# A change to a kernel

A Trainium2 kernel in raw Bass. Each change is traced through the code before it is run; then its result is given, and at the end why.

## The inputs

From the reference program:

~~~python
kernel_name = 'mk_conv_seq_d2_conv_nchw64_r4_22c021'
~~~

The reference program's inputs, by name, type and shape:

~~~text
x: float32 [8, 16, 64, 64]
L0_conv_ln_w: float32 [16]
L0_conv_ln_b: float32 [16]
L0_conv_dw_w: float32 [16, 1, 3, 3]
L0_conv_dw_b: float32 [16]
L0_conv_eca_w1: float32 [1, 1, 3]
L0_conv_eca_w2: float32 [1, 1, 3]
L0_conv_eca_w3: float32 [1, 1, 3]
L0_conv_eca_wc: float32 [1, 3, 3]
L0_conv_wq: float32 [16, 16]
L0_conv_wk: float32 [16, 16]
L0_conv_wv: float32 [16, 16]
L0_conv_down_w: float32 [8, 1, 2, 2]
L0_conv_down_b: float32 [8]
L0_conv_sa_w: float32 [1, 16]
L0_conv_sa_b: float32 [1]
L0_conv_po_w: float32 [16, 16]
L0_conv_po_b: float32 [16]
L1_conv_w_off: float32 [27, 16, 3, 3]
L1_conv_b_off: float32 [27]
L1_conv_w: float32 [16, 16, 3, 3]
L1_conv_b: float32 [16]
L1_conv_gamma: float32 [16]
L1_conv_beta: float32 [16]
~~~

## The kernel

This version passes the check below. Parts that the changes do not touch are left out, as marked.

~~~python
from contextlib import ExitStack
import numpy as np
import concourse.bass as bass
from concourse import mybir
F32 = mybir.dt.float32
ALU = mybir.AluOpType
ACT = mybir.ActivationFunctionType
AX = mybir.AxisListType
B, C, H, W = 8, 16, 64, 64
HW = H * W
P = B * C
WS = 8
NWR = H // WS
CS = C // 2
SCALE = CS ** -0.5
SHIFT = WS // 2
HE = H + SHIFT
K1 = WS * WS
K2 = (WS // 2) ** 2
CH = 512
NCH = HW // CH
RPC = CH // W
KK = 9
OC = 3 * KK
PAIRS = B // 2
BR = 4
NR = 2 * BR + 1
# ... lines 28 to 31 left out
NA = KK * NR
PXR = 8
GR = 2
# ... lines 35 to 39 left out
UB = 3
XS = (H + 2) * (W + 2)
_WCOLS = [("wq", C), ("wk", C), ("wv", C), ("po", C), ("sa", 1), ("woff", KK * OC), ("w", KK * C),
          ("ln_w", 1), ("ln_b", 1), ("dw_b", 1), ("po_b", 1), ("dw", KK), ("down", 4), ("down_b", 1),
          ("b", 1), ("gamma", 1), ("beta", 1)]
_RCOLS = [("w1", 3), ("w2", 3), ("w3", 3), ("wc", 9), ("sa_b", 1)]
_CCOLS = [("bmask", B), ("bmod", PAIRS), ("kxadd", 1), ("wide", 7 * B), ("ident", P), ("eps_bn", 1), ("e0", 2), ("e1", 2), ("h1", B), ("ec", C), ("spread", 4 * P), ("eps_ln", 1), ("bmt", P), ("osum", P),
          ("negx", 1), ("xg", CH), ("pick", PAIRS * OC), ("jrel", NR),
# ... lines 48 to 57 left out
CFIRST = CCOL["ident"][0]
def constants():
# ... lines 60 to 64 left out
    put("ident", np.eye(P, dtype=np.float32))
# ... lines 66 to 82 left out
    put("xg", isx[:, None] * (np.arange(CH) % W)[None].astype(np.float32))
# ... lines 84 to 91 left out
def build(nc, x, wpack, rpack, boff, consts, selc, out):
    ctx = ExitStack()
    with ctx:
        def sb(name, shape, dt=F32):
            return ctx.enter_context(nc.sbuf_tensor(name, shape, dt))
        def sem(name):
            return ctx.enter_context(nc.semaphore(name))
# ... lines 99 to 108 left out
        two = sb("two", [P, 2, 2 * CH])
        rs = two[:, 0, CH:CH + P * 2].rearrange("p (h a) -> p h a", h=2)
        small = sb("small", [P, 64])
# ... lines 112 to 129 left out
        kv = cut(NWR * NWR * 2 * K2)
        x1 = cut(HW)
# ... lines 132 to 136 left out
        sxf = cut(KK * 2 * CH // 2)
# ... lines 138 to 144 left out
        cut2 = cutter("region2", 2 * 2 * KK * W + UB * 2 * NA * C)
        kb = cut2(2 * WS * 2 * (K1 + K2)).rearrange("p (u w k) -> p u w k", u=2, w=WS)
        vb = cut2(2 * WS * B * K2).rearrange("p (u w k) -> p u w k", u=2, w=WS)
        ee = cut2(2 * B * (K1 + K2)).rearrange("p (u k) -> p u k", u=2)
        pts = cut2(2 * 5 * P).rearrange("p (u t k) -> p u t k", u=2, t=5)
        v0 = cut2(2 * 2 * P).rearrange("p (u w a b c) -> p u w a b c", u=2, w=2, a=4, b=2)
# ... lines 151 to 156 stand in the diff
        wt = cut2(2 * 2 * KK * W).rearrange("p (u q k s) -> p u q k s", u=2, q=2, k=KK)
        uu = cut2(UB * 2 * NA * C).rearrange("p (u o a) -> p u o a", u=2 * UB, o=C)
        band_rows = uu[:, 2].rearrange("p o a -> p (o a)").rearrange("p (k a) -> p k a", k=KK)
        def xs_of(g):
            return (xs_soon, xs_late)[g // 2][:, g % 2 * XS:(g % 2 + 1) * XS]
        py = x0t[:, 0:H * PAIRS * KK]
        x0 = x0t[:, :]
        PS = ctx.enter_context(nc.psum_tensor("PS", [P, 8, 512], F32))
        def w_(name):
            return wr[:, WCOL[name][0]:WCOL[name][1]]
        def r_(name):
            return rp[:, RCOL[name][0]:RCOL[name][1]]
        def c_(name, parts=P):
            return cst[0:parts, CCOL[name][0]:CCOL[name][1]]
        def grid(flat, c):
            return flat.rearrange("p (r c) -> p r c", c=c)
        ident = c_("ident")
        xe3, ye3, x13, xp3 = grid(xe, HE), grid(ye, HE), grid(x1, W), grid(xp[:, :], W + 2)
        x03 = grid(x0, W)
        img4 = img.rearrange("p (k r o) -> p k r o", k=KK, o=C)
        os4 = osam.rearrange("p (r g o) -> p r g o", g=PAIRS, o=C)
# ... lines 178 to 184 stand in the diff
        def end(ap, n):
            return ap.unsqueeze(len(ap.shape)).to_broadcast(list(ap.shape) + [n])
        def done(n, per=1):
            return (n + 3) * per
        def free(n, per=1):
            return (n + 1) * per
        x_in, w_in, b_in = [sem("x_in%d" % j) for j in range(4)], sem("w_in"), sem("b_in")
        c_in, k_in = sem("c_in"), sem("k_in")
        mean_ready, wb_ready, woff_ready, pads_ready = sem("mean_ready"), sem("wb_ready"), sem("woff_ready"), sem("pads_ready")
        mu_ready, xc_ready, sq_ready, var_ready = sem("mu_ready"), sem("xc_ready"), sem("sq_ready"), sem("var_ready")
        std_ready, rstd_ready, xn_ready, ln_ready = sem("std_ready"), sem("rstd_ready"), sem("xn_ready"), sem("ln_ready")
        ext_ready = sem("ext_ready")
# ... lines 197 to 203 stand in the diff
        kb_ready, vb_ready, s_ready, vt_ready, max_ready = sem("kb_ready"), sem("vb_ready"), sem("s_ready"), sem("vt_ready"), sem("max_ready")
        sub_ready, exp_ready, rcp_ready = sem("sub_ready"), sem("exp_ready"), sem("rcp_ready")
        vt_out, pt_ready, pt_out, o_ready = sem("vt_out"), sem("pt_ready"), sem("pt_out"), sem("o_ready")
        on_ready, ot_ready, ye_out, yext_ready = sem("on_ready"), sem("ot_ready"), sem("ye_out"), sem("yext_ready")
        yc_ready, gate_ready, sg_ready, gx_ready = sem("yc_ready"), sem("gate_ready"), sem("sg_ready"), sem("gx_ready")
# ... lines 209 to 242 left out
        def stream(eng, pair):
            def chunks(f):
                f(0, 0)
                with eng.Fori(0, (NCH - 2) // 2) as i:
                    f(2 * i + 1, 1)
                    f(2 * i + 2, 0)
                f(NCH - 1, 1)
# ... lines 250 to 255 stand in the diff
            for g in range(PAIRS):
                row = W * (g // 2) + OC * (g % 2) + KK
                eng.dma_start(px_dram[g + h * PAIRS, bass.ds(n * RPC, RPC)].rearrange("r k c -> k r c"),
                              two[row:row + KK, u, h * CH:(h + 1) * CH].rearrange("p (r c) -> p r c", c=W)).then_inc(px_stored[u], 16)
        @block.sync
        def _(sp):
            flat_x = x.rearrange("b c h w -> (b c) (h w)")
            for j, (c, d) in enumerate(XPARTS):
                if j == len(XPARTS) - 1:
                    sp.dma_start(cst[:, CFIRST:], consts[:, CFIRST:]).then_inc(k_in, 16)
                sp.dma_start(x0[:, c * CH:d * CH], flat_x[:, c * CH:d * CH]).then_inc(x_in[j], 16)
# ... lines 267 to 276 left out
            def load_px(g, y, line):
                for h in range(2):
                    sp.dma_start(px[W * h:W * (h + 1), line:line + GR, :].rearrange("p r a -> p (r a)"),
                                 px_dram[bass.ds(g + h * PAIRS, 1), bass.ds(y, GR)].rearrange("b r k c -> b (r k c)").to_broadcast([W, GR * KK * W])
# ... lines 281 to 303 left out
            with sp.Fori(0, 4) as n:
                sp.wait_ge(r_ready, n + 1)
                sp.dma_start(out.rearrange("b c h w -> (b c) (h w)")[:, bass.ds(n * 1024, 1024)],
                             z[:, bass.ds(n * 1024, 1024)]).then_inc(stored, 16)
            sp.wait_ge(stored, 64)
        @block.gpsimd
        def _(pool):
            pool.memset(small[:, 62:63], 0.0).then_inc(warm_ready, 1)
# ... lines 312 to 325 left out
            for slot, name in ((WQ, "wq"), (WK, "wk"), (WV, "wv"), (PO, "po")):
                pool.tensor_tensor(bd[:, slot, :].rearrange("p (b c) -> p b c", b=B), mid(w_(name), B), end(c_("bmask"), C), ALU.mult).then_inc(wb_ready, 1)
            pool.tensor_tensor(bd[:, SA, :].rearrange("p (b c) -> p b c", b=B), end(c_("bmask"), C),
                               w_("sa").unsqueeze(1).to_broadcast([P, B, C]), ALU.mult).then_inc(wb_ready, 1)
            def extend_columns(n):
                pool.wait_ge(ln_ready, done(n))
                pool.tensor_copy(xe3[:, RPC * n:RPC * (n + 1), W:HE], xe3[:, RPC * n:RPC * (n + 1), 0:SHIFT]).then_inc(ext_ready, 1)
            extend_columns(0)
            pool.wait_ge(ext_ready, 1)
            pool.tensor_copy(xe3[:, H:HE, :], xe3[:, 0:SHIFT, :]).then_inc(ext_ready, 1)
            for n in range(1, NCH):
                extend_columns(n)
            pool.tensor_tensor(wg[:, :, :], mid(w_("w"), PAIRS), end(c_("bmod"), KK * C), ALU.mult).then_inc(wg_ready, 1)
# ... lines 339 to 344 stand in the diff
                    pool.wait_ge(vt_ready, done(4 * i - 5))
                pool.tensor_tensor(
                    vb[:, i % 2].rearrange("p w (b k) -> p w b k", b=B),
                    kv4[:, WS * i:WS * (i + 1), 1, :].unsqueeze(2).to_broadcast([P, WS, B, K2]),
                    mid(c_("h1"), WS).unsqueeze(3).to_broadcast([P, WS, B, K2]), ALU.mult).then_inc(vb_ready, 1)
            stage_values(0)
# ... lines 351 to 359 stand in the diff
            pool.tensor_copy(ye3[:, 0:H, 0:SHIFT], ye3[:, 0:H, W:HE]).then_inc(yext_ready, 1)
            pool.sem_inc(gx_ready, 2)
            with pool.Fori(0, NCH // 2) as step:
                for u in range(2):
                    n = 2 * step + u
                    pool.wait_ge(sg_ready, done(n))
                    pool.sem_inc(pool_turn, 1)
                    pool.tensor_tensor(two[:, u, CH:], two[:, u, CH:], x1[:, bass.ds(n * CH, CH)], ALU.mult).then_inc(gx_ready, 1)
# ... lines 368 to 373 left out
            def stage(g, yc, u, h):
                pool.tensor_tensor(
                    two[:, u, :].rearrange("p (r h c) -> p r h c", h=2, c=W)[:, :, h, :],
                    xp3[:, bass.ds(RPC * yc + 1, RPC), 1:1 + W],
                    c_("bmask")[:, bass.ds(g + h * PAIRS, 1)].unsqueeze(2).to_broadcast([P, RPC, W]),
                    ALU.mult).then_inc(is_ready, 1)
            def difference(g, yc, rows_of_band):
                rows = bass.ds(RPC * yc, RPC)
                pool.tensor_tensor(
                    aw4[:, rows],
                    py4[:, rows, bass.ds(g, 1), :].rearrange("p r g k -> p (r g) k").unsqueeze(3).to_broadcast([P, RPC, KK, NR]),
                    mid(rows_of_band, RPC).unsqueeze(2).to_broadcast([P, RPC, KK, NR]), ALU.subtract).then_inc(ad_ready, 1)
            def modulate(n, g, yc):
                rows = bass.ds(RPC * yc, RPC)
                pool.wait_ge(ar_ready, done(n))
                pool.sem_inc(pool_turn, 1)
                pool.tensor_tensor(
                    aw4[:, rows], aw4[:, rows],
                    mk4[:, rows, bass.ds(g, 1), :].rearrange("p r g k -> p (r g) k").unsqueeze(3).to_broadcast([P, RPC, KK, NR]),
                    ALU.mult).then_inc(aw_ready, 1)
# ... lines 394 to 398 left out
            def tables_ahead():
                for n in range(PAIRS * STEPS):
# ... lines 401 to 405 left out
                    pool.tensor_tensor(two_rows[:, :, :, 0:2 * THIRD - KEEP], two_rows[:, :, :, 0:2 * THIRD - KEEP],
                                       two_rows[:, :, :, KEEP:2 * THIRD], ALU.add).then_inc(half_ready, 1)
                    pool.wait_ge(u_ready, 3 * n + 6)
                    pool.wait_ge(half_ready, n + 1)
                    pool.tensor_tensor(two_rows[:, :, :, 0:THIRD], two_rows[:, :, :, 0:THIRD],
                                       two_rows[:, :, :, 2 * THIRD:NA], ALU.add).then_inc(fold_ready, 1)
            def tables(p, g, band):
# ... lines 413 to 424 left out
                for yc in range(NCH):
                    difference(g, yc, c_("jabs")[:, bass.ds(band * NR, NR)])
# ... lines 427 to 430 left out
        def _(dve):
# ... lines 432 to 437 left out
            v.tensor_scalar(bd[:, MEAN, :].rearrange("p (b c) -> p b c", b=B), end(c_("bmask"), C), 1.0 / C, None, ALU.mult).then_inc(mean_ready, 1)
            def deviations(n):
                rows = slice(n * RPC, (n + 1) * RPC)
                dve.wait_ge(mu_ready, n + 1)
                v.tensor_tensor(xe3[:, rows, 0:W], x03[:, rows, :], grid(PS[:, 0, :], W), ALU.subtract).then_inc(xc_ready, 1)
# ... lines 443 to 445 left out
            def normalise(n):
                rows = xe3[:, n * RPC:(n + 1) * RPC, 0:W].rearrange("p (c r) w -> p c r w", r=2)
                dve.wait_ge(rb_ready, n + 1)
                v.tensor_tensor(rows, rows, PS[:, 2:6, 0:P].rearrange("p c (r w) -> p c r w", r=2), ALU.mult).then_inc(xn_ready, 1)
            def halve(m, taps):
                dve.wait_ge(v_out, done(2 * m + 1))
                dve.wait_ge(k_out, done(2 * m + 1))
                for tap in taps:
                    for t, src in enumerate((kw, vw)):
                        o = kv4[:, 2 * NWR * m:2 * NWR * (m + 1), t, :].rearrange("p w (r s) -> p w r s", r=4)
                        s4 = src[:, 2 * m * CH:2 * (m + 1) * CH].rearrange("p (w r a s b) -> p a b w r s", r=4, a=2, s=4, b=2)[:, tap // 2, tap % 2]
                        if tap == 0:
                            ins = v.tensor_scalar(o, s4, w_("down")[:, 0:1], w_("down_b") if t == 0 else 0.0, ALU.mult, ALU.add)
                        else:
                            dve.wait_ge(down_step, 8 * m + 2 * tap - 1 + t)
                            ins = v.scalar_tensor_tensor(o, s4, w_("down")[:, tap:tap + 1], o, ALU.mult, ALU.add)
                        ins.then_inc(down_step, 1)
# ... lines 463 to 478 left out
            def scores(n, u):
# ... lines 480 to 487 left out
                v.tensor_tensor(ee[:, u, 0:B * K1].rearrange("p (r e k) -> p r e k", e=2, k=K1), s0,
                                end(top[:, 0], K1), ALU.subtract).then_inc(sub_ready, 1)
                v.tensor_tensor(ee[:, u, B * K1:].rearrange("p (r e k) -> p r e k", e=2, k=K2), s1,
                                end(top[:, 1], K2), ALU.subtract).then_inc(sub_ready, 1)
# ... lines 492 to 494 left out
                             PS[:, 4, CS:CS + 2 * (P - 1)].rearrange("p (t k) -> p t k", t=2)[:, :, 0:P - 1:C]).then_inc(rcp_ready, 1)
            def normalise_heads(n, u):
                dve.wait_ge(rcp_ready, done(n))
                dve.wait_ge(ot_ready, free(n))
                for hd in range(2):
# ... lines 500 to 525 stand in the diff
                    scores(n, jj % 2)
                    conv_taps(which[:-1], i)
                    if n >= 2:
                        invert(n - 2, jj % 2)
                    conv_taps(which[-1:], i)
                    if n >= 2:
# ... lines 532 to 548 stand in the diff
            dve.wait_ge(eca_sum, 1)
            v.tensor_scalar(ecab[:, 4:20], PS[0:B, 6, 0:C], 1.0 / HW, None, ALU.mult).then_inc(eca_step, 1)
            dve.wait_ge(eca_step, 4)
            steps = 4
            for t in range(3):
                for j, d in enumerate((1, 2, 4)):
                    zz = ecab[:, 33 + 20 * j:33 + 20 * j + C]
                    src = ecab[:, 4 + (t - 1) * d:4 + (t - 1) * d + C]
                    wc = r_("w%d" % (j + 1))[0:B, t:t + 1]
                    if t == 0:
                        ins = v.tensor_scalar(zz, src, wc, None, ALU.mult)
                    else:
                        dve.wait_ge(eca_step, steps - 2)
                        ins = v.scalar_tensor_tensor(zz, src, wc, zz, ALU.mult, ALU.add)
                    ins.then_inc(eca_step, 1)
                    steps += 1
            for j in range(3):
                for t in range(3):
                    src = ecab[:, 32 + 20 * j + t:32 + 20 * j + t + C]
# ... lines 568 to 570 left out
                    if j == t == 0:
                        ins = v.tensor_scalar(acc, src, wc, None, ALU.mult)
                    else:
                        ins = v.scalar_tensor_tensor(acc, src, wc, acc, ALU.mult, ALU.add)
                    ins.then_inc(eca_step, 1)
# ... lines 576 to 579 left out
            for kx in range(3):
                part, e = slice(32 * kx, 32 * (kx + 1)), 2 * (kx % 2)
                v.tensor_tensor(
                    woff[part, :, 0:2 * OC].rearrange("p t (b k) -> p t b k", b=2),
                    w_("woff")[part].rearrange("p (t x k) -> p t x k", t=3, k=OC)[:, :, kx, :].unsqueeze(2).to_broadcast([32, 3, 2, OC]),
                    mid(c_("bmod")[part, e:e + 2], 3).unsqueeze(3).to_broadcast([32, 3, 2, OC]), ALU.mult).then_inc(woff_ready, 1)
            dve.wait_ge(eca_back, 1)
            v.tensor_tensor(small[:, 32:48], PS[:, 6, 32:48], c_("ec"), ALU.mult).then_inc(eca_step, 1)
            dve.wait_ge(eca_step, steps + 1)
            v.reduce_sum(small[:, 1:2], small[:, 32:48], axis=AX.X).then_inc(eca_step, 1)
            dve.wait_ge(eca_step, steps + 2)
            dve.wait_ge(yext_ready, 2)
            def attended(n, u):
                dve.wait_ge(y_used, free(n))
                v.tensor_scalar(grid(two[:, u, 0:CH], W), ye3[:, bass.ds(n * RPC, RPC), 0:W],
                                small[:, 1:2], w_("down_b"), ALU.mult, ALU.add).then_inc(yc_ready, 1)
            def residual(n):
                dve.wait_ge(po_ready, done(n))
                v.scalar_tensor_tensor(xp3[:, n * RPC + 1:(n + 1) * RPC + 1, 1:1 + W], grid(PS[:, 2 + n % 4, :], W), w_("po_b"),
                                       x03[:, n * RPC:(n + 1) * RPC, :], ALU.add, ALU.add).then_inc(xl_ready, 1)
# ... lines 600 to 605 left out
            def peak(n):
                dve.wait_ge(py_out, done(n, 2))
                v.tensor_reduce(small[:, 16 + n:17 + n], py[:, n * RPC * PAIRS * KK:(n + 1) * RPC * PAIRS * KK], AX.X, ALU.max,
                                apply_absolute_value=True).then_inc(off_part, 1)
            for n in range(NCH):
# ... lines 611 to 614 left out
                for h in range(2):
                    v.scalar_tensor_tensor(two[:, n % 2, h * CH:(h + 1) * CH], PS[:, 2 * h + n % 2, :],
                                           bcol[:, :], c_("xg"), ALU.add, ALU.add).then_inc(om_out, 1)
# ... lines 618 to 621 left out
            v.reduce_max(small[:, 10:11], small[:, 16:16 + NCH], axis=AX.X).then_inc(off_max, 1)
            dve.wait_ge(off_row, 1)
            v.reduce_max(small[0:1, 11:12], PS[0:1, 3, 0:P], axis=AX.X).then_inc(off_step, 1)
            dve.wait_ge(off_step, 1)
            v.tensor_scalar(flag[:, :], small[0:1, 11:12], float(BR), None, ALU.is_gt).then_inc(flag_ready, 1)
            def products(n, line, u):
                for t in range(3):
                    dve.wait_ge(t_ready, 3 * n + t + 5)
                    v.tensor_tensor(
                        uu[:, 2 * u:2 * u + 2, :, THIRD * t:THIRD * (t + 1)], PS[:, 2 * t:2 * t + 2, 0:THIRD * C].rearrange("p h (a o) -> p h o a", o=C),
                        aw4[:, bass.ds(line, 2), 3 * t:3 * t + 3, :].rearrange("p h k j -> p h (k j)").unsqueeze(2).to_broadcast([P, 2, C, THIRD]),
                        ALU.mult).then_inc(u_ready, 1)
            def totals(line, g):
                return os4[:, bass.ds(line, 2), bass.ds(g, 1), :].rearrange("p y g o -> p y (g o)")
            def interpolate_all():
                def add(n):
                    b = 2 * (n % UB)
                    dve.wait_ge(fold_ready, done(n))
                    v.tensor_reduce(totals(2 * (n % STEPS), n // STEPS), uu[:, b:b + 2, :, 0:KEEP], AX.X, ALU.add).then_inc(os_ready, 1)
                for n in range(PAIRS * STEPS):
# ... lines 642 to 646 left out
                    if n > 0:
                        add(n - 1)
                add(PAIRS * STEPS - 1)
            def interpolate(p, g, band):
                dve.wait_ge(aw_ready, p * NCH + NCH + LAST + 1)
                dve.sem_inc(dve_turn, 1)
                with dve.Fori(0, STEPS) as step:
# ... lines 654 to 657 left out
                    part = small[:, 16:48].rearrange("p (y o) -> p y o", y=2)
                    v.tensor_reduce(part, uu[:, 0:2], AX.X, ALU.add).then_inc(part_ready, 1)
                    dve.wait_ge(part_ready, n + 1)
                    v.tensor_tensor(totals(2 * step, g), totals(2 * step, g), part, ALU.add).then_inc(os_ready, 1)
# ... lines 662 to 667 left out
            with dve.Else():
# ... lines 669 to 671 left out
                v.tensor_tensor(py4, py4, c_("yabs").rearrange("p (r k) -> p r k", k=KK).unsqueeze(2).to_broadcast([P, H, PAIRS, KK]),
                                ALU.add).then_inc(abs_ready, 1)
# ... lines 674 to 678 left out
            with dve.Fori(0, NCH) as n:
                dve.wait_ge(z_ready, done(n))
                dve.sem_inc(dve_turn, 1)
                v.bn_stats(bns[:, bass.ds(6 * n, 6)], z[:, bass.ds(n * CH, CH)]).then_inc(stats_ready, 1)
            dve.wait_ge(stats_ready, NCH)
            v.bn_aggr(small[:, 2:4], bns).then_inc(bn_sum, 1)
            dve.wait_ge(bn_mean, 1)
            v.tensor_scalar(small[:, 4:5], PS[:, 6, 0:1], -1.0 / B, None, ALU.mult).then_inc(bn_step, 1)
            dve.wait_ge(bn_step, 1)
            v.tensor_tensor(small[:, 5:6], small[:, 2:3], small[:, 4:5], ALU.add).then_inc(bn_step, 1)
            dve.wait_ge(bn_step, 2)
            v.scalar_tensor_tensor(small[:, 9:10], small[:, 5:6], small[:, 5:6], small[:, 3:4], ALU.mult, ALU.add).then_inc(bn_sq, 1)
            dve.wait_ge(bn_std, 1)
            v.reciprocal(small[:, 6:7], small[:, 6:7]).then_inc(bn_step, 1)
            dve.wait_ge(bn_step, 3)
            v.tensor_tensor(small[:, 6:7], small[:, 6:7], w_("gamma"), ALU.mult).then_inc(bn_step, 1)
            dve.wait_ge(bn_step, 4)
            v.scalar_tensor_tensor(small[:, 7:8], small[:, 4:5], small[:, 6:7], w_("beta"), ALU.mult, ALU.add).then_inc(bn_aff, 1)
            with dve.Fori(0, 4) as n:
                dve.wait_ge(f_ready, n + 1)
                zc = z[:, bass.ds(n * 1024, 1024)]
                v.tensor_tensor(grid(zc, W), grid(zc, W), xp3[:, bass.ds(n * 16 + 1, 16), 1:1 + W], ALU.add).then_inc(r_ready, 1)
        @block.scalar
        def _(act):
# ... lines 703 to 709 left out
            for s, n in ((k_out, 2), (ln_ready, 2), (q_out, 2), (v_out, 2), (exp_ready, 2), (vt_out, 6), (pt_out, 4),
# ... lines 711 to 713 left out
            a.activation(small[:, 63:64], small[:, 62:63], ACT.Sqrt)
            def squares(n):
                act.wait_ge(xc_ready, n + 1)
                act.wait_ge(var_ready, n - 1 if n >= 2 else 0)
                a.activation(grid(two[:, n % 2, 0:CH], W), xe3[:, n * RPC:(n + 1) * RPC, 0:W], ACT.Square).then_inc(sq_ready, 1)
            def deviation(h):
                act.wait_ge(var_ready, 4 * (h + 1))
                a.activation(rs[:, h], PS[:, 1, 0:P], ACT.Sqrt, bias=c_("eps_ln")).then_inc(std_ready, 1)
            def affine(n):
                rows = xe3[:, n * RPC:(n + 1) * RPC, 0:W]
                act.wait_ge(xn_ready, n + 1)
                a.activation(rows, rows, ACT.Identity, bias=w_("ln_b"), scale=w_("ln_w")).then_inc(ln_ready, 1)
            def by_rows(n):
                for j, (dst, s) in enumerate(((kw, k_out), (vw, v_out), (qw, q_out))):
                    act.wait_ge(qkv_ready, 3 * n + j + 1)
                    a.activation(dst[:, n * CH:(n + 1) * CH].rearrange("p (j r c) -> p r j c", j=NWR, r=WS),
                                 PS[:, 6 + (3 * n + j) % 2, :].rearrange("p (r j c) -> p r j c", j=NWR, r=WS), ACT.Copy).then_inc(s, 1)
# ... lines 731 to 745 left out
            def stage_keys(i, e):
# ... lines 747 to 749 left out
                a.activation(kb[:, i % 2, :, K1 * e:K1 * (e + 1)], kw[:, i * CH:(i + 1) * CH].rearrange("p (w k) -> p w k", k=K1),
                             ACT.Copy, scale=c_("e0")[:, e:e + 1]).then_inc(kb_ready, 1)
                a.activation(kb[:, i % 2, :, 2 * K1 + K2 * e:2 * K1 + K2 * (e + 1)], kv4[:, WS * i:WS * (i + 1), 0, :],
                             ACT.Copy, scale=c_("e1")[:, e:e + 1]).then_inc(kb_ready, 1)
# ... lines 754 to 758 left out
            def values(n, u):
                act.wait_ge(vt_ready, done(n))
                act.wait_ge(o_ready, free(n))
                for h in range(2):
                    a.activation(v0[64 * h:64 * (h + 1), u, :, :, h, 0:CS],
                                 PS[64 * h:64 * (h + 1), 5, 0:P // 2].rearrange("p (w a c) -> p w a c", w=2, a=4),
                                 ACT.Copy).then_inc(vt_out, 1)
                a.activation(v1[:, u].rearrange("p w (b c) -> p (w b) c", b=B)[:, :, CS:], PS[:, 5, P // 2:3 * P // 2].rearrange("p (b c) -> p b c", c=CS),
                             ACT.Copy).then_inc(vt_out, 1)
            def exps(n, u):
                act.wait_ge(sub_ready, done(n, 2))
                a.activation(ee[:, u, :], ee[:, u, :], ACT.Exp, scale=SCALE).then_inc(exp_ready, 1)
            def probs(n, u):
# ... lines 772 to 777 stand in the diff
                for_rows = ye3[:, bass.ds(row, WS), col:col + 2 * WS] if not isinstance(row, int) else ye3[:, row:row + WS, col:col + 2 * WS]
# ... lines 779 to 797 stand in the diff
                    exps(n - 1, (n - 1) % 2)
# ... lines 799 to 814 stand in the diff
                i = step * 2
                for u in range(2):
                    n = i + u
                    act.wait_ge(gate_ready, done(n))
                    act.wait_ge(po_ready, free(n))
                    a.activation(two[:, u, CH:], PS[:, u, :], ACT.Sigmoid, bias=r_("sa_b")).then_inc(sg_ready, 1)
            def hats(n, i, loads):
                rows = px[:, GR * i:GR * (i + 1), :].rearrange("p q a -> p (q a)")
                act.wait_ge(px_in[i], 32 * loads)
                act.sem_inc(act_turn, 1)
                a.activation(rows, rows, ACT.Abs, bias=c_("negx")).then_inc(ab_ready, 1)
                act.wait_ge(t_ready, 3 * n + 1)
                act.wait_ge(ab_ready, done(n))
                a.activation(wt[:, i % 2].rearrange("p q k s -> p (q k s)"), rows, ACT.Relu, bias=1.0, scale=-1.0).then_inc(wt_ready, 1)
            def slots_out(q, slot, b, bank):
                act.wait_ge(slot_ready, done(q))
                act.sem_inc(act_turn, 1)
                a.activation(img4[:, :, bass.ds(slot, ROUNDS[b]), :].rearrange("p k r o -> p r k o"),
                             PS[:, bank, 0:KK * C * ROUNDS[b]].rearrange("p (r k o) -> p r k o", k=KK, o=C), ACT.Copy).then_inc(row_out, 1)
            def image_chunk(n, yc, u):
                act.wait_ge(im_ready, done(n))
                act.sem_inc(act_turn, 1)
                for b, k in enumerate((3, 3, 2)):
                    a.activation(img4[:, :, bass.ds(RPC * yc + TOP + 3 * b, k), :].rearrange("p k r o -> p r k o"),
                                 PS[:, 4 * u + b, 0:144 * k].rearrange("p (r k o) -> p r k o", k=KK, o=C),
                                 ACT.Copy).then_inc(im_out, 1)
            def hat(n, yc, stage):
                rows = aw4[:, bass.ds(RPC * yc, RPC)].rearrange("p r k j -> p (r k j)")
                act.wait_ge((ad_ready, aa_ready)[stage], done(n) + stage * NR)
                act.sem_inc(act_turn, 1)
                if stage == 0:
                    a.activation(rows, rows, ACT.Abs).then_inc(aa_ready, 1)
                else:
                    a.activation(rows, rows, ACT.Relu, bias=1.0, scale=-1.0).then_inc(ar_ready, 1)
            def distance(g, yc, js):
                rows = bass.ds(RPC * yc, RPC)
                for j in js:
                    a.activation(aw4[:, rows, :, j], py4[:, rows, bass.ds(g, 1), :].rearrange("p r g k -> p (r g) k"), ACT.Abs,
                                 bias=c_("jrel")[:, NR - 1 - j:NR - j]).then_inc(aa_ready, 1)
            def vertical_hat(n, yc):
                rows = aw4[:, bass.ds(RPC * yc, RPC)].rearrange("p r k j -> p (r k j)")
                act.wait_ge(aa_ready, NR * n + NR + 2)
                act.sem_inc(act_turn, 1)
                a.activation(rows, rows, ACT.Relu, bias=1.0, scale=-1.0).then_inc(ar_ready, 1)
            def weights_ahead():
                def pair(g, last, chunks):
                    def chunk(c, u):
                        s = g * NCH + c
                        first, end = (isinstance(c, int) and c == e for e in (0, NCH - 1))
                        slot = TOP + H - RPC if first else c * RPC + TOP - RPC
                        for i in range(SPC):
                            hats(s * SPC + i, i, s + 1)
                            if i in (1, 3) and (first or not last):
                                b = i // 2
                                slots_out(3 * s + b, slot + 3 * b, b, 6 + (u + b) % 2)
                            if i < 3 and not (last and end):
                                distance(g + 1 if end else g, 0 if end else c + 1, range(3 * i, 3 * i + 3))
                            if i == 3 and not (last and end):
                                vertical_hat(s + 1, 0 if end else c + 1)
                        if first or not last:
# ... lines 875 to 877 left out
            def weights(p, g, band):
# ... lines 879 to 883 left out
                a.activation(band_rows.rearrange("p k (r o) -> p k r o", o=C), img4[:, :, bass.ds(band * NR + TOP, NR), :], ACT.Copy).then_inc(band_ready, 1)
# ... lines 885 to 890 left out
            def first_out(q, slot, b):
                act.wait_ge(fi_ready, q + 1)
                a.activation(img4[:, :, slot:slot + ROUNDS[b], :].rearrange("p k r o -> p r k o"),
                             PS[:, 6 + q % 2, 0:KK * C * ROUNDS[b]].rearrange("p (r k o) -> p r k o", k=KK, o=C), ACT.Copy).then_inc(fi_out, 1)
            def samples_out(n):
                act.wait_ge(tr_ready, done(n))
                for q in range(2):
                    rows, src = slice(n * RPC + 4 * q, n * RPC + 4 * q + 4), PS[:, 4 + q, 0:4 * PAIRS * OC].rearrange("p (r g k) -> p r g k", r=4, k=OC)
                    a.activation(py4[:, rows], src[:, :, :, 0:KK], ACT.Copy).then_inc(py_out, 1)
                    a.activation(mk4[:, rows], src[:, :, :, 2 * KK:3 * KK], ACT.Sigmoid).then_inc(mk_out, 1)
# ... lines 901 to 915 left out
            with act.Fori(0, NCH // 2) as step:
                for u in range(2):
# ... lines 918 to 920 left out
                    a.activation(z[:, bass.ds(n * CH, CH)], PS[:, u, :], ACT.Identity, bias=w_("b")).then_inc(z_ready, 1)
            act.wait_ge(bn_var, 1)
            a.activation(small[:, 6:7], PS[:, 6, 1:2], ACT.Sqrt, bias=c_("eps_bn"), scale=1.0 / B).then_inc(bn_std, 1)
            act.wait_ge(bn_aff, 1)
            with act.Fori(0, 4) as n:
                zc = z[:, bass.ds(n * 1024, 1024)]
                a.activation(zc, zc, ACT.Relu, bias=small[:, 7:8], scale=small[:, 6:7]).then_inc(f_ready, 1)
        @block.tensor
        def _(pe):
            def mm(o, l, r, start=True, stop=True):
                return nc.tensor.matmul(o, l, r, start=start, stop=stop)
# ... lines 932 to 935 left out
            def means(n):
# ... lines 937 to 941 left out
                mm(PS[:, 0, :], bd[:, MEAN, :], x0[:, n * CH:(n + 1) * CH]).then_inc(mu_ready, 1)
            def variances(n):
# ... lines 944 to 947 left out
                for c in range(4):
                    ins = mm(PS[32 * c:32 * (c + 1), 1, 0:P], cst[:, at:at + 4 * B], two[:, n % 2, P * c:P * (c + 1)], start=n % 4 == 0, stop=n % 4 == 3)
                ins.then_inc(var_ready, 1)
            def spread(n):
# ... lines 952 to 955 left out
                for c in range(4):
                    part = slice(32 * c, 32 * (c + 1))
                    ins = mm(PS[:, 2 + c, 0:P], cst[part, at:at + P], rs[part, n // 4, :])
                ins.then_inc(rb_ready, 1)
            def projections(n):
                pe.wait_ge(ext_ready, min(n + 3, NCH + 1))
                src = xe3[:, n * WS + SHIFT:(n + 1) * WS + SHIFT, SHIFT:SHIFT + W]
                for j, (slot, s, m) in enumerate(((WK, v_out, n - 1), (WV, q_out, n - 1), (WQ, k_out, n))):
                    pe.wait_ge(s, done(m))
                    mm(PS[:, 6 + (3 * n + j) % 2, :], bd[:, slot, :], src).then_inc(qkv_ready, 1)
# ... lines 966 to 986 left out
            def scores(n, u):
                i, g = n // 4, 2 * (n % 4)
                pe.wait_ge(kb_ready, 4 * (i + 1))
                pe.wait_ge(q_out, done(i))
                pe.wait_ge(sub_ready, 2 * n + 4)
                for r in range(B // 2):
                    part = slice(32 * r, 32 * (r + 1))
                    for w in range(2):
                        at = (2 * n + w) * K1
                        ins = mm(PS[64 * w:64 * (w + 1), r, 0:2 * (K1 + K2)], qw[part, at:at + K1], kb[part, i % 2, g + w, :])
                ins.then_inc(s_ready, 1)
            def values(n, u):
# ... lines 999 to 1003 left out
                head0 = ident.rearrange("p (t e c) -> p t e c", t=4, e=2)
                for w in range(2):
                    at = (2 * n + w) * K1
                    for d in range(2):
                        mm(PS[64 * d:64 * (d + 1), 5, 32 * w:32 * (w + 1)], vw[:, at:at + K1], head0[:, :, d, 0:CS])
                for w in range(2):
                    ins = mm(PS[:, 5, 64 * (w + 1):64 * (w + 2)], vb[:, i % 2, g + w, :], ident.rearrange("p (b c) -> p b c", c=C)[:, :, CS:])
                ins.then_inc(vt_ready, 1)
# ... lines 1012 to 1019 stand in the diff
            def attend(n, u):
                pe.wait_ge(pt_out, done(n, 2))
                pe.wait_ge(vt_out, done(n, 3))
                pe.wait_ge(on_ready, 2 * n + 4)
                for w in range(2):
                    part = slice(64 * w, 64 * (w + 1))
                    for t in range(4):
                        mm(PS[part, 4, 32 * t:32 * (t + 1)].rearrange("p (b c) -> p b c", b=2)[:, :, 0:CS + 1], pts[:, u, t, part], v0[:, u, w, t, :, 0:CS + 1])
                    ins = mm(PS[part, 4, P:2 * P].rearrange("p (b c) -> p b c", c=C)[:, :, CS - 1:], pts[:, u, 4, part],
                             v1[:, u, w, :].rearrange("p (b c) -> p b c", c=C)[:, :, CS - 1:])
                ins.then_inc(o_ready, 1)
            def back(n, u):
                pe.wait_ge(on_ready, done(n, 2))
# ... lines 1033 to 1045 stand in the diff
                    values(n, n % 2)
            pe.wait_ge(pt_out, done(31, 2))
            pe.wait_ge(eca_step, 3)
            mm(PS[0:B, 6, 0:C], c_("bmask"), small[:, 16:32]).then_inc(eca_sum, 1)
            pe.wait_ge(eca_gate, 1)
            pe.wait_ge(eca_step, 4)
            pe.wait_ge(pt_out, done(31, 2))
            mm(PS[:, 6, 32:48], cst[0:B, CCOL["bmt"][0]:CCOL["bmt"][1]], ecab[:, 108:108 + C]).then_inc(eca_back, 1)
            def gate(n):
# ... lines 1055 to 1057 left out
                mm(PS[:, u, :], bd[:, SA, :], two[:, u, 0:CH]).then_inc(gate_ready, 1)
                if n >= 4:
                    pe.wait_ge(xl_ready, done(n - 4))
                mm(PS[:, 2 + n % 4, :], bd[:, PO, :], two[:, u, 0:CH], stop=False).then_inc(y_used, 1)
            gate(0)
            gate(1)
            for n in range(NCH):
                pe.wait_ge(gx_ready, done(n))
                mm(PS[:, 2 + n % 4, :], bd[:, PO, :], two[:, n % 2, CH:], start=False).then_inc(po_ready, 1)
# ... lines 1067 to 1069 left out
            def offsets(n, u):
                pe.wait_ge(om_out, free(n, 2))
                for h in range(2):
                    for ky in range(3):
                        for side in range(2):
                            ins = mm(PS[W * side:W * (side + 1), 2 * h + u, :], woff[0:96, ky, :],
                                     grid(xs_of(2 * h + side), W + 2)[0:96, n * RPC + ky:n * RPC + ky + RPC, 0:W], start=ky == 0, stop=ky == 2)
                    ins.then_inc(om_ready, 1)
            def image_rows(g, y, bank, b):
                for r in range(ROUNDS[b]):
                    for h in range(2):
                        part = slice(W * h, W * (h + 1))
                        ins = mm(PS[part, bank, KK * C * r:KK * C * (r + 1)], xp3[part, y + 3 * b + r + 1, 1:1 + W], wg[part, g, :])
                return ins
            def first(n):
# ... lines 1085 to 1088 left out
            def to_samples(n, u):
# ... lines 1090 to 1092 left out
                for r in range(RPC):
                    for h in range(2):
                        q, line = r % 2, 2 * (r // 2) + h
                        ins = mm(PS[64 * q:64 * (q + 1), 4 + line // 4, (line % 4) * PAIRS * OC:(line % 4 + 1) * PAIRS * OC],
                                 two[:, u, h * CH + r * W:h * CH + (r + 1) * W], c_("pick"))
                ins.then_inc(tr_ready, 1)
            pe.wait_ge(wg_ready, 1)
            pe.wait_ge(woff_ready, 3)
            for n in range(NCH):
# ... lines 1102 to 1104 left out
                if n >= 1:
                    first(n - 1)
                    to_samples(n - 1, (n - 1) % 2)
            to_samples(NCH - 1, (NCH - 1) % 2)
            def image_row(bank, at, u, r):
                return mm(PS[:, bank, at:at + KK * C], two[:, u, P * r:P * (r + 1)], w_("w"))
            def image_chunk(n, u):
                pe.wait_ge(is_ready, done(n, 2))
                pe.wait_ge(im_out, free(n, 3))
                for r in range(RPC):
                    ins = image_row(4 * u + r // 3, 144 * (r % 3), u, r)
                ins.then_inc(im_ready, 1)
# ... lines 1117 to 1119 left out
            def taps(n, u, rows_of):
                pe.wait_ge(wt_ready, done(n))
                for t in range(3):
                    pe.wait_ge(u_ready, 3 * n + t + 1)
                    pe.sem_inc(pe_turn, 1)
                    for k in range(3 * t, 3 * t + 3):
                        for h, q in ((0, 0), (1, 1), (0, 1), (1, 0)):
                            image, row = slice(W * h, W * (h + 1)), slice(W * q, W * (q + 1))
                            ins = mm(PS[row, 2 * t + h, 144 * (k % 3):144 * (k % 3 + 1)], wt[image, u, q, k, :], rows_of(k, q)[image])
                    ins.then_inc(t_ready, 1)
# ... lines 1130 to 1134 left out
            mm(PS[0:1, 3, 0:P], small[:, 10:11], ident).then_inc(off_row, 1)
            pe.wait_ge(zeros_ready, 2)
            def sample_all():
                def pair(g):
                    def chunk(c, u):
                        s = g * NCH + c
                        here = c == 0 or g < PAIRS - 1
                        for i in range(SPC):
# ... lines 1143 to 1145 left out
                            taps(s * SPC + i, i % 2, lambda k, q, y=c * RPC + 2 * i: img4[:, k, y + q + k // 3:y + q + k // 3 + NR, :])
# ... lines 1147 to 1150 left out
            def sample(p, g, band):
# ... lines 1152 to 1157 left out
                with pe.Fori(0, STEPS // 2) as step:
                    for u in range(2):
                        taps(p * STEPS + 2 * step + u, u, lambda k, q: band_rows[:, k, :])
            branches(pe, sample_all, sample)
            pe.wait_ge(ob_ready, 1)
            for n in range(NCH):
                pe.wait_ge(z_ready, free(n))
                for r in range(SPC):
                    for h in range(2):
                        line = RPC * n + 2 * r + h
                        ins = mm(PS[64 * h:64 * (h + 1), n % 2, P * r:P * (r + 1)], osam[:, PAIRS * C * line:PAIRS * C * (line + 1)], ident)
                ins.then_inc(ot2_ready, 1)
            pe.wait_ge(bn_sum, 1)
            mm(PS[:, 6, 0:1], c_("osum"), small[:, 2:3]).then_inc(bn_mean, 1)
            pe.wait_ge(bn_sq, 1)
            mm(PS[:, 6, 1:2], c_("osum"), small[:, 9:10]).then_inc(bn_var, 1)
def kernel(**inputs):
# ... lines 1175 to 1180 left out
    parts = {
# ... lines 1182 to 1188 left out
    rows = {"w1": a[L0 + "eca_w1"], "w2": a[L0 + "eca_w2"], "w3": a[L0 + "eca_w3"], "wc": a[L0 + "eca_wc"], "sa_b": a[L0 + "sa_b"]}
# ... lines 1190 to 1203 left out
~~~

## The check

Each version is built for the chip and then run in the instruction-level simulator with its race detector on. The run must end, and the outputs must be finite and agree with the reference within bounds. A version can fail by a data race, a semaphore race, a deadlock, NaN or inf, wrong values, a read of memory that it has not written, or a refusal by the build. The simulator fills memory that was never written with NaN and refuses most reads of bytes that still belong to an earlier tile. The race detector takes semaphore waits and drains, with what follows from them, as order. Queue order serves between TensorE's matmuls and transposes, except in the row-tile case below; on another engine it does not order a compute instruction's write after an earlier compute instruction's read, whatever the distance. It also counts as data races, when nothing orders them, two engines on one PSUM bank and 32-partition quadrant, reads included; two matmuls from different row tiles of one tiling mode into one bank and quadrant; and two Pool instructions in which different Q7 cores both read or both write the same 16 partitions, the cores being counted from each operand's start partition. A wait on an engine's compute instruction covers its earlier compute instructions. Most reads of SBUF or PSUM bytes last written under another tensor's name are refused, padding included.

## Change 1, to the kernel above

~~~diff
--- before.py
+++ after.py
@@ -151,6 +151,7 @@
         v1 = cut2(2 * 2 * P).rearrange("p (u w k) -> p u w k", u=2, w=2)
         on = cut2(2 * P).rearrange("p (u k) -> p u k", u=2)
         sm = cut2(2 * 3 * 2 * B).rearrange("p (u t k) -> p u t k", u=2, t=3)
+        dd = cut2(KK * P).rearrange("p (t k) -> p t k", t=KK)
         cut2(None)
         xs_soon = cut2(PAIRS // 2 * XS)
         cut2(None)
@@ -178,7 +179,6 @@
         aw4 = aw.rearrange("p (r k j) -> p r k j", k=KK, j=NR)
         mk4 = mk.rearrange("p (r g k) -> p r g k", g=PAIRS, k=KK)
         py4 = py.rearrange("p (r g k) -> p r g k", g=PAIRS, k=KK)
-        tap1 = two[:, 0, 0:WS * (W - 1)].rearrange("p (r c) -> p r c", c=W - 1)
         kv4 = kv.rearrange("p (w t k) -> p w t k", t=2, k=K2)
         def mid(ap, n):
             return ap.unsqueeze(1).to_broadcast([ap.shape[0], n, ap.shape[1]])
@@ -197,7 +197,7 @@
         warm_ready, rb_ready = sem("warm_ready"), sem("rb_ready")
         woff_zero = sem("woff_zero")
         qkv_ready, q_out, k_out, v_out = sem("qkv_ready"), sem("q_out"), sem("k_out"), sem("v_out")
-        lead_step, lead_ready = sem("lead_step"), sem("lead_ready")
+        dd_ready, cv_ready, cv_out = sem("dd_ready"), sem("cv_ready"), sem("cv_out")
         down_step, conv_step, eca_step = sem("down_step"), sem("conv_step"), sem("eca_step")
         x1_sum = sem("x1_sum")
         eca_sum, eca_pre, eca_gate, eca_back = sem("eca_sum"), sem("eca_pre"), sem("eca_gate"), sem("eca_back")
@@ -250,6 +250,8 @@
             with eng.Fori(0, PAIRS - 1) as g:
                 pair(g, False, chunks)
             pair(PAIRS - 1, True, chunks)
+        TAPS = [(0, 0), (0, -1), (0, 1)] + [(dy, dx) for dy in (-1, 1) for dx in (-1, 0, 1)]
+        ON_PE = 3
         block = ctx.enter_context(nc.Block())
         LAST = 2
         def store_px(eng, n, u, h):
@@ -339,6 +341,7 @@
             pool.wait_ge(b_in, 32)
             pool.tensor_tensor(bcol[:, :], bcol[:, :], c_("kxadd"), ALU.add).then_inc(wb_ready, 1)
             pool.wait_ge(k_in, 16)
+            pool.tensor_tensor(dd, mid(ident, KK), end(w_("dw"), P), ALU.mult).then_inc(dd_ready, 1)
             def stage_values(i):
                 pool.wait_ge(down_step, 8 * (i // 2 + 1))
                 if i >= 2:
@@ -351,9 +354,6 @@
             for i in range(NWR):
                 if i < NWR - 1:
                     stage_values(i + 1)
-                    pool.wait_ge(lead_step, 2 * i + 2)
-                    rows = x13[:, WS * (i + 1):WS * (i + 2), 1:W]
-                    pool.tensor_tensor(rows, rows, tap1, ALU.add).then_inc(lead_ready, 1)
             pool.wait_ge(ye_out, done(31))
             pool.tensor_copy(ye3[:, 0:SHIFT, SHIFT:HE], ye3[:, H:HE, SHIFT:HE]).then_inc(yext_ready, 1)
             pool.wait_ge(yext_ready, 1)
@@ -500,26 +500,19 @@
                     v.tensor_tensor(on[:, u, :].rearrange("p (b c) -> p b c", b=B)[:, :, CS * hd:CS * (hd + 1)],
                                     PS[:, 4, hd * P:(hd + 1) * P].rearrange("p (b c) -> p b c", b=B)[:, :, CS * hd:CS * (hd + 1)],
                                     end(sm[:, u, 2, B * hd:B * (hd + 1)], CS), ALU.mult).then_inc(on_ready, 1)
-            taps = [(0, 0)] + [(dy, dx) for dy in (-1, 0, 1) for dx in (-1, 0, 1) if (dy, dx) != (0, 0)]
             def conv_taps(which, i):
-                first, last = i == 0, i == NWR - 1
-                before = 0 if first else (KK - 2) * i
                 for t in which:
-                    dy, dx = taps[t]
+                    dy, dx = TAPS[t]
                     wcol = w_("dw")[:, 3 * (dy + 1) + dx + 1:3 * (dy + 1) + dx + 2]
-                    above, below = int(first and dy < 0), int(last and dy > 0)
+                    below = int(i == NWR - 1 and dy > 0)
                     ca, cb = max(0, -dx), W - max(0, dx)
-                    src = xe3[:, bass.ds(WS * i + above + dy, WS - above - below), ca + dx:cb + dx]
-                    dst = x13[:, bass.ds(WS * i + above, WS - above - below), ca:cb]
-                    if t == 0:
-                        ins = v.tensor_scalar(dst, src, wcol, w_("dw_b"), ALU.mult, ALU.add)
+                    src = xe3[:, WS * i + dy:WS * (i + 1) + dy - below, ca + dx:cb + dx]
+                    dst = x13[:, WS * i:WS * (i + 1) - below, ca:cb]
+                    if t == ON_PE:
+                        dve.wait_ge(cv_out, 4 * i + 1)
                     else:
-                        if t == 2 and not first:
-                            dve.wait_ge(lead_ready, i)
-                        else:
-                            dve.wait_ge(conv_step, before + t)
-                        ins = v.scalar_tensor_tensor(dst, src, wcol, dst, ALU.mult, ALU.add)
-                    ins.then_inc(conv_step, 1)
+                        dve.wait_ge(conv_step, (KK - ON_PE) * (i - 1) + t - ON_PE)
+                    v.scalar_tensor_tensor(dst, src, wcol, dst, ALU.mult, ALU.add).then_inc(conv_step, 1)
             def four_steps(i, parts):
                 for jj, which in enumerate(parts):
                     n = 4 * i + jj
@@ -532,17 +525,18 @@
                         normalise_heads(n - 2, jj % 2)
                     if i == 1:
                         halve(NCH // 2 - 1, (jj,))
-            parts = (range(2, 4), range(4, 6), range(6, 8), range(8, 9))
-            four_steps(0, (range(0, 3), range(3, 5), range(5, 7), range(7, 9)))
+            parts = (range(3, 4), range(4, 6), range(6, 7), range(7, 9))
+            four_steps(0, ((), (), (), ()))
             for i in range(1, NWR):
                 four_steps(i, parts)
             for n in (30, 31):
                 invert(n, n % 2)
                 normalise_heads(n, n % 2)
-            dve.wait_ge(conv_step, (KK - 2) * NWR + 2)
+            dve.wait_ge(conv_step, (KK - ON_PE) * (NWR - 1))
             v.reduce_sum(small[:, 48 + NWR:49 + NWR], x1[:, (H - WS) * W:], axis=AX.X).then_inc(eca_step, 1)
             dve.wait_ge(eca_step, 1)
-            dve.wait_ge(x1_sum, NWR - 1)
+            dve.wait_ge(x1_sum, NWR - 2)
+            dve.wait_ge(cv_out, 1)
             v.reduce_sum(small[:, 0:1], small[:, 49:49 + NWR], axis=AX.X).then_inc(eca_step, 1)
             dve.wait_ge(eca_step, 2)
             v.tensor_scalar(small[:, 16:32], c_("ec"), small[:, 0:1], None, ALU.mult).then_inc(eca_step, 1)
@@ -772,6 +766,7 @@
                 act.wait_ge(pt_ready, done(n))
                 act.wait_ge(o_ready, free(n))
                 a.activation(pts[:, u, 0:4, :].rearrange("p t k -> p (t k)"), PS[:, 6, :], ACT.Copy).then_inc(pt_out, 1)
+                act.wait_ge(cv_ready, min(n + 1, 27) + 2)
                 a.activation(pts[:, u, 4, :], PS[:, 7, 0:P], ACT.Copy).then_inc(pt_out, 1)
             def write(n, row, col):
                 act.wait_ge(ot_ready, done(n))
@@ -779,19 +774,16 @@
                 a.activation(for_rows.rearrange("p r (w c) -> p w r c", w=2),
                              PS[:, 5, 256:256 + P].rearrange("p (w r c) -> p w r c", w=2, r=WS), ACT.Copy).then_inc(ye_out, 1)
             act.wait_ge(pads_ready, 6)
-            def lead(i):
-                a.activation(x13[:, WS * i:WS * (i + 1), :], xe3[:, WS * i:WS * (i + 1), 0:W], ACT.Identity,
-                             bias=w_("dw_b"), scale=w_("dw")[:, 4:5]).then_inc(lead_step, 1)
-            def lead_left(i):
-                if i >= 2:
-                    act.wait_ge(lead_ready, i - 1)
-                a.activation(tap1, xe3[:, WS * i - 1:WS * (i + 1) - 1, 0:W - 1], ACT.Copy, scale=w_("dw")[:, 0:1]).then_inc(lead_step, 1)
+            def conv_rows(n):
+                act.wait_ge(cv_ready, n + 2)
+                a.activation(x13[:, WS + 2 * n:WS + 2 * n + 2, :], PS[:, 7, P:2 * P].rearrange("p (r c) -> p r c", c=W), ACT.Identity,
+                             bias=w_("dw_b")).then_inc(cv_out, 1)
             def row_sum(i):
-                act.wait_ge(conv_step, (KK - 2) * (i + 1) + 2)
+                act.wait_ge(conv_step, (KK - ON_PE) * i)
                 rows = x1[:, i * CH:(i + 1) * CH]
                 a.activation(rows, rows, ACT.Copy, accum_out=small[:, i + 49:i + 50]).then_inc(x1_sum, 1)
-            lead(1)
-            lead_left(1)
+            act.wait_ge(cv_ready, 1)
+            a.activation(x1[:, 0:CH], PS[:, 6, :], ACT.Identity, bias=w_("dw_b"), accum_out=small[:, 49:50]).then_inc(cv_out, 1)
             for n in range(36):
                 i, jj = n // 4, n % 4
                 if 1 <= n <= 32:
@@ -799,16 +791,14 @@
                     values(n - 1, (n - 1) % 2)
                 if n >= 4:
                     write(n - 4, WS * (i - 1) + SHIFT, 16 * jj + SHIFT)
-                if jj == 0 and 1 <= i < NWR - 1:
-                    lead_left(i + 1)
-                if jj == 0 and 1 <= i < NWR:
+                if jj == 0 and 2 <= i < NWR:
                     row_sum(i - 1)
                 if jj in (1, 2) and i < NWR - 1:
                     stage_keys(i + 1, jj - 1)
-                if jj == 3 and i < NWR - 2:
-                    lead(i + 2)
                 if 1 <= n <= 32:
                     probs(n - 1, (n - 1) % 2)
+                if n < 28:
+                    conv_rows(n)
             act.wait_ge(eca_pre, 1)
             a.activation(ecab[:, 108:108 + C], ecab[:, 92:92 + C], ACT.Sigmoid).then_inc(eca_gate, 1)
             with act.Fori(0, NCH // 2) as step:
@@ -1012,8 +1002,7 @@
             def probs(n, u):
                 pe.wait_ge(exp_ready, done(n))
                 pe.wait_ge(pt_out, 2 * n + 4)
-                if n == 0:
-                    pe.wait_ge(q_out, done(NCH - 1))
+                pe.wait_ge(cv_out, min(n + 1, 28) + 1)
                 for t in range(5):
                     ins = nc.tensor.transpose(PS[:, 6, P * t:P * (t + 1)] if t < 4 else PS[:, 7, 0:P], ee[:, u, P * t:P * (t + 1)], ident)
                 ins.then_inc(pt_ready, 1)
@@ -1033,13 +1022,27 @@
                 pe.wait_ge(ye_out, n + 2)
                 pe.wait_ge(vt_out, done(min(n + 2, 31), 3))
                 nc.tensor.transpose(PS[:, 5, 256:256 + P], on[:, u, :], ident).then_inc(ot_ready, 1)
+            def conv_taps(out, row, rows, which):
+                for t in which:
+                    dy, dx = TAPS[t]
+                    above = int(row == 0 and dy < 0)
+                    ca, cb = max(0, -dx), W - max(0, dx)
+                    ins = mm(out.rearrange("p (r c) -> p r c", c=W)[:, above:, ca:cb], dd[:, 3 * (dy + 1) + dx + 1, :],
+                             xe3[:, row + above + dy:row + rows + dy, ca + dx:cb + dx], start=t == which[0], stop=t == which[-1])
+                ins.then_inc(cv_ready, 1)
             for n in range(35):
                 if n < 32:
                     scores(n, n % 2)
+                if n == 0:
+                    pe.wait_ge(dd_ready, 1)
+                    pe.wait_ge(q_out, done(NCH - 1))
+                    conv_taps(PS[:, 6, :], 0, WS, range(KK))
                 if 2 <= n <= 33:
                     attend(n - 2, n % 2)
                 if 1 <= n <= 32:
                     probs(n - 1, (n - 1) % 2)
+                if n < 28:
+                    conv_taps(PS[:, 7, P:2 * P], WS + 2 * n, 2, range(ON_PE))
                 if n >= 3:
                     back(n - 3, (n - 3) % 2)
                 if n < 32:
~~~

### Trace

1. Hunks, in order.
- `dd = cut2(KK * P)`: 9·128 floats in region2, after `sm`.
- `tap1` (a view of `two`) is removed.
- `lead_step`, `lead_ready` give way to `dd_ready`, `cv_ready`, `cv_out`.
- `TAPS` and `ON_PE = 3` are added.
- Pool gains the `dd` product and loses its tap1 addition.
- DVE `conv_taps` does taps 3..8 for blocks i ≥ 1; `parts` and the closing waits change.
- ACT `probs` waits on `cv_ready`; `lead`/`lead_left` become `conv_rows` and one bank 6 evacuation; `row_sum` counts change.
- PE `probs` waits on `cv_out`; a PE `conv_taps` writes bank 6 once, then bank 7 columns 128:256 for 28 trips.

2. Space. `cutter("region2", 2*2*KK*W + UB*2*NA*C)` is 2304 + 3·2·81·16 = 10080 floats. In use: kb 2560, vb 2048, ee 1280, pts 1280, v0 512, v1 512, on 256, sm 192, which makes 8640. With dd 1152 the sum is 9792, so it fits with no growth of the tensor.

3. Who else owns dd's bytes, 8640..9792? `xs_soon` is 2·66·66 = 8712 floats, so it overlaps dd in 72 floats; `uu` overlaps too. The xs_soon writer is in left-out lines. `uu` is written by DVE long after PE trip 27. As `kb` and `on` share xs_soon too, its bulk must be filled after attention. An early write confined to floats 8640..8712 is not shown, and the printed lines give no ground for one.

4. Is dd right and ready? `pool.tensor_tensor(dd, mid(ident, KK), end(w_("dw"), P), ALU.mult)` has shapes [128,9,128] throughout, all in SBUF, legal for Pool. It stands after `pool.wait_ge(k_in, 16)`, and Pool has already read `w_` and waited for it. dd[:, k, :] is diag(dw[:, k]), so lhsT.T @ rhs scales each channel. PE has `pe.wait_ge(dd_ready, 1)` before its first use.

5. PE geometry. Block 0: `conv_taps(PS[:, 6, :], 0, WS, range(KK))`. For dy = -1, above = 1: output rows 1..7, source rows 0:7, both 7 rows. For dy = 1, source rows 1:9, 8 rows. For dx = -1, output columns 1:64 take source 0:63. The first tap (0,0) has start and covers all 512 columns, so later partial taps add where the bit is set. Later trips use dy = 0 only: row 8+2n, 2 rows; n = 27 gives rows 62, 63. No row 64 is taken for a border tap. Each group runs without another group in between.

6. Does start in bank 7 harm the transposed probabilities in columns 0:128? The Trainium skill's PSUM page says `first_mm` clears bits over the bank and leaves bytes; those transposes do not accumulate further. The data survive. Conv operands have K = 128 over all partitions, so no separate row tiles arise in banks 6 or 7.

7. Is xe complete when PE reads it? The last `projections` waits `ext_ready` ≥ min(10, 9) = 9, that is all 8 column extensions plus the row copy. Pool's extensions each wait `ln_ready`, up to done(7), hence all ACT affine writes are covered.

8. First use of banks 6 and 7. `pe.wait_ge(q_out, done(NCH - 1))` is 10; q_out starts at 2 and gains 8, so it means the last of ACT's by_rows reads. k and v were read earlier by the same ACT queue. Both banks are free.

9. Bank 7, steady state. cv_ready is 1 after bank 6 and n+2 after conv_taps(n); cv_out counts likewise. PE trip n writes transposes for n-1, then conv n. Could ACT read columns 0:128 while conv is being written? ACT `probs(n)` waits `min(n + 1, 27) + 2`; n = 0 needs 3, which is conv_taps(1); n = 13 needs 16, conv_taps(14); n = 31 needs 29, the final total 1+28. So the read follows the conv write. The next PE write, probs(n+1), waits pt_out 2(n+1)+4 = 2n+6, both copies of n, and cv_out min(n+2,28)+1, conv_rows(n+1) done while n+1 ≤ 27. Closed at both ends. Bank 6: probs(0) waits cv_out ≥ 2, past the block 0 evacuation.

10. Is there a cycle of waits? ACT before its loop waits cv_ready 1, which needs PE scores(0), hence kb_ready 4. The loop stages only key blocks 1 onward, so block 0's keys must come from the left-out lines before it, ahead of the new wait. ACT trip 0 then does conv_rows(0), PE trip 1 gets cv_out 2. On trip n, ACT probs(n-1) needs conv_taps(n), which PE issues directly after probs(n-1) with no intervening wait. PE probs(n-1) needs conv_rows(n-1), at the end of ACT trip n-1. ACT write(n-4) needs back(n-4) of PE trip n-1; that needs vt_out for n-2, already ACT trip n-1. No cycle.

11. DVE. Block i needs conv_rows(4i-4..4i-1); the last gives cv_out 4i+1, exactly `dve.wait_ge(cv_out, 4 * i + 1)`. At i = 1 this is 5, ACT trip 3; DVE meets it in step 4, after scores(4). ACT trip 3 needs exps(2) and earlier work, supplied by DVE steps up to 2. At i = 7 it is 29. `row_sum(i-1)` at ACT trip 4i needs DVE step 4i-1, whose cv_out wait was met at ACT trip 4(i-1)-1. No cycle.

12. DVE chain. For t = 4, i = 1 the wait is 1; t = 8 waits 5; the block ends at 6. t = 4, i = 7 waits 37. Every read-modify-write of x1 waits on its predecessor. The parts cover 3, 4, 5, 6, 7, 8. Empty tuples for block 0 slice safely. For i = 7, dy = 1: source 57:64, destination 56:63, 7 rows each. The bias enters once, in ACT's Identity.

13. Sums. Block 0 uses accum column 49, row_sum 1..6 columns 50..55, DVE column 56; `reduce_sum` reads 49:57. Waits are x1_sum 6 (six calls), cv_out 1, eca_step 1, and conv_step 42 = 6·7 before the last block. row_sum(i) waits 6i, all taps of block i. ACT's in-place write there follows DVE's writes by that wait.

14. Removed waits. Pool lost lead_step, but its next ye copy waits `ye_out` done(31). The `tap1` view of `two` has no reader left. Each new semaphore is incremented by one engine: dd_ready Pool, cv_ready PE, cv_out ACT, so no count can be met by mixed increments.

15. Forecast. The riskiest new access is conv_taps sharing bank 7 with ACT's reads; it closes by `act.wait_ge(cv_ready, min(n + 1, 27) + 2)` on one side and the `pt_out` and `cv_out` waits of PE `probs` on the other. The residual doubt is the unseen xs_soon writer over dd's 72 floats. The version is expected to pass.

Verdict before the run: it passes the check (chance of passing: 86 in 100).

### Result

The version passed the check. It also gave the right result on a Trainium2 chip.

## Why change 1 passed

A near version failed with a data race:

~~~text
PsumBankConflict: PSUM bank conflict (core 0): Activation READ(PS) and the earlier PE WRITE(PS) both use PSUM bank 7, partitions 0-31, and nothing orders them: the earlier instruction is PE instruction #138 and engine Activation is only synchronized with PE instructions through #135.
Prior Instruction I-6305 :  PE Matmult out=[dt.float32@PS_set+3712:[[4096, 128], [64, 2], [1, 63]]] in=[dt.float32@region_set+681:[[27904, 128], [68, 2], [1, 63]], dt.float32@region2_set+9184:[[10080, 128], [1, 128]]] start_tensor_calc=False stop_tensor_calc=True tile_size=(128, 128) tile_position=(0, 0)  update:S[cv_ready]++1
[cut]
~~~

From that version to this one:

~~~diff
--- before.py
+++ after.py
@@ -767,4 +767,5 @@
                 act.wait_ge(o_ready, free(n))
                 a.activation(pts[:, u, 0:4, :].rearrange("p t k -> p (t k)"), PS[:, 6, :], ACT.Copy).then_inc(pt_out, 1)
+                act.wait_ge(cv_ready, min(n + 1, 27) + 2)
                 a.activation(pts[:, u, 4, :], PS[:, 7, 0:P], ACT.Copy).then_inc(pt_out, 1)
             def write(n, row, col):
@@ -1002,6 +1003,5 @@
                 pe.wait_ge(exp_ready, done(n))
                 pe.wait_ge(pt_out, 2 * n + 4)
-                if n == 0:
-                    pe.wait_ge(cv_out, 1)
+                pe.wait_ge(cv_out, min(n + 1, 28) + 1)
                 for t in range(5):
                     ins = nc.tensor.transpose(PS[:, 6, P * t:P * (t + 1)] if t < 4 else PS[:, 7, 0:P], ee[:, u, P * t:P * (t + 1)], ident)
@@ -1043,5 +1043,4 @@
                     probs(n - 1, (n - 1) % 2)
                 if n < 28:
-                    pe.wait_ge(cv_out, n + 1)
                     conv_taps(PS[:, 7, P:2 * P], WS + 2 * n, 2, range(ON_PE))
                 if n >= 3:
~~~

The riskiest place is PSUM bank 7: PE transposes fill columns 0:128, `conv_taps` fills 128:256, and ACT reads both parts. The deciding rule, from the check's description and the PSUM page, is that two engines conflict on one bank and quadrant even at different columns.

The near version's write at `PS_set+3712` is bank 7, column 128. Its source `region_set+681` is row 10, column 1 if `xe` starts the tensor, and `stop` is True: the last tap of `conv_taps(1)`, #138. ACT is synchronized only through #135, likely the last transpose of `probs(0)`; three tap matmuls follow. The reader is unnamed, likely `a.activation(pts[:, u, 4, :], PS[:, 7, 0:P], ACT.Copy)`. Its `pt_ready` wait covers the transposes, not the taps, and PE's `cv_out` wait there asked only for `conv_rows(0)`.

The added `act.wait_ge(cv_ready, min(n + 1, 27) + 2)` asks for 3 at n = 0: the bank 6 group, `conv_taps(0)` and `conv_taps(1)`. In the other direction, the `exp_ready` wait of PE `probs(n)`, in both versions, keeps it from writing bank 7 while `conv_rows(n)` reads it, since ACT issues `exps(n)` after `conv_rows(n)`; `pe.wait_ge(cv_out, min(n + 1, 28) + 1)` asks for the same read again.

The trace in hindsight. Step 9 decided it; its counts 3, 16 and 29 recount correctly.

Step 2, "sm 192": 2·3·2·8 is 96, so the earlier pieces total 8544, not 8640, and the end is 9696, not "9792". The message agrees: 9184 is 8544 + 5·128.

Step 3, "8640..9792" and "72 floats": dd spans 8544..9696 and xs_soon overlaps it in 168 floats; step 15 repeats "72 floats". The conclusion that it fits stands.

Steps 3 and 10 rested on left-out lines: the xs_soon writer and the staging of block 0's keys. The pass settles both doubts for the simulator, and the chip run gave the right result.

To carry over. When matmuls are added to a PSUM bank that another engine already evacuates in the same quadrant, check that every read of the bank waits for the new matmuls issued behind the data it wants, or those matmuls for the read, and that the next writes wait for every reader, even at disjoint columns.
